# A change to a kernel

A Trainium2 kernel in raw Bass for eight cores. Each change is traced through the code before it is run; then its result is given, and at the end why.

## The inputs

From the reference program:

~~~python
kernel_name = 'mk_seq_postln_d1_jaxref_1024_2b0b7f'
~~~

The reference program's inputs, by name, type and shape, before any split over the cores:

~~~text
L0_attn_x: float32 [4, 4096, 1024]
L0_attn_W_in: float32 [1024, 3072]
L0_attn_b_in: float32 [3072]
L0_attn_k0: float32 [1, 1024, 128]
L0_attn_k1: float32 [1, 1024, 128]
L0_attn_gamma: float32 [1024]
L0_attn_beta: float32 [1024]
L0_attn_W_out: float32 [1024, 1024]
L0_attn_b_out: float32 [1024]
L0_ffn_norm1_w: float32 [1024]
L0_ffn_w1: float32 [4096, 1024]
L0_ffn_act_scale: float32 [1]
L0_ffn_act_bias: float32 [1]
L0_ffn_norm2_w: float32 [4096]
L0_ffn_w2: float32 [1024, 4096]
~~~

## The kernel

This version passes the check below. Parts that the changes do not touch are left out, as marked.

~~~python
import numpy as np
import ml_dtypes
import concourse.bass as bass
import concourse.mybir as mybir
from concourse.bass_utils import run_bass_kernel_spmd
F32 = mybir.dt.float32
BF16 = mybir.dt.bfloat16
F16 = mybir.dt.float16
F8 = mybir.dt.float8e4
OP = mybir.AluOpType
ACT = mybir.ActivationFunctionType
AX = mybir.AxisListType.X
BFnp = ml_dtypes.bfloat16
D = 1024
# ... lines 15 to 18 left out
NHALO = 2
NT = 16
NALL = NHALO + NT
NWELEM = float(HID * D)
LEAD = 8
# ... lines 24 to 49 left out
def build_nc():
# ... lines 51 to 54 left out
    x_halo = din("x_halo", [NHALO * TILE, D])
    hm = din("hm", [128, NHALO])
# ... lines 57 to 59 left out
    gamma_t = din("gamma_t", [128, 8])
    beta_t = din("beta_t", [128, 8])
    W_out = din("W_out", [D, D])
    b_out = din("b_out", [1, D])
    nw1_r = din("nw1_r", [1, D])
    w1_t = din("w1_t", [D, HID])
    as_i = din("as_i", [1, 1])
    ab_i = din("ab_i", [1, 1])
    nw2_r = din("nw2_r", [1, HID])
    w2_t = din("w2_t", [HID, D])
    phase_d = din("c_phase", [128, 896], BF16)
    out_d = nc.dram_tensor("out", [NT * TILE, D], F32, kind="ExternalOutput").ap()
    sc_w2 = nc.dram_tensor("sc_w2", [128, 16 * D], F8, kind="Internal").ap()
    sc_nw2 = nc.dram_tensor("sc_nw2", [1, HID], BF16, kind="Internal").ap()
    sc_xp = nc.dram_tensor("sc_xp", [NT * TILE, D], BF16, kind="Internal").ap()
    ar = Arena(nc)
# ... lines 76 to 82 stand in the diff
    beta_s = A("beta_s", [128, 8], F32)
    cc = A("cc", [128, 4], F32)
    asab = A("asab", [128, 2], F32)
    wsum = [A(f"wsum{i}", [128, 32], F32) for i in range(2)]
    wq = [A(f"wq{i}", [128, 4], F32) for i in range(2)]
    ln = {p: A("ln" + p, [128, 5 * NALL], F32) for p in "12"}
    stat = A("stat", [128, 8 * NT], F32)
    ch = A("ch", [128, 8 * 2 * NT], F32)
    mv3 = A("mv3", [128, 8 * NT], F32)
    bnst = A("bnst", [128, 24], F32)
# ... lines 93 to 98 left out
    Wg = [A(f"Wg{g}", [128, 8 * D], BF16) for g in range(3)]
# ... lines 100 to 102 left out
    Ktab = [[A(f"K{k}{n}", [128, D], BF16) for n in "CI"] for k in range(2)]
# ... lines 104 to 117 left out
    Pb = [A(f"Pb{i}", [128, D], BF16) for i in range(4)]
    y2 = A("y2", [128, D], BF16)
    y2T = A("y2T", [128, D], BF16)
    xpo = A("xpo", [128, D], BF16)
    lnj = A("lnj", [128, D], F8)
    kept_w = [A(f"kept{i}", [128, D], F8) for i in range(2)]
    o_stg = ar.cur
    stg = [A(f"stg{i}", [128, 1024], F32) for i in range(5)]
    ar.cur = o_wq1
    xr_head = [A(f"xrh{i}", [128, D], F32) for i in range(3)]
    v_head = [A(f"vh{i}", [128, D], BF16) for i in range(5)]
    xnT_head = [A(f"xnTh{i}", [128, D], BF16) for i in range(5)]
# ... lines 130 to 135 stand in the diff
    orow_in = A("orow_in", [1, D], BF16)
    ar.cur = o_wg
    wq2a = A("wq2a", [128, 16 * D], F8)
    wq2b = A("wq2b", [128, 16 * D], F8)
    t2f = [A(f"t2f{i}", [128, D], F32) for i in range(4)]
    ar.cur = o_kt
    r1s = [A(f"r1s{i}", [128, D], F32) for i in range(2)]
    ar.cur = o_rows
    nw1r = A("nw1r", [128, D], BF16)
    xpsq = A("xpsq", [128, D], BF16)
# ... lines 146 to 148 left out
    t1 = A("t1", [128, D], F32)
# ... lines 150 to 164 left out
    def xnT_b(j):
        return xnT_head[j] if j < 5 else xnT_own[(j - 5) % 4]
    from contextlib import ExitStack
    ctx = ExitStack()
    ps = [ctx.enter_context(nc.psum_tensor(f"ps{i}", [128, 1024], F32)) for i in range(4)]
    psT = [p.bitcast(BF16) for p in ps]
    def sem(name):
        return ctx.enter_context(nc.semaphore(name))
    def sems(name, n):
        return [sem(f"{name}{i}") for i in range(n)]
    from concourse.hw_specs import get_activation_tables
    sin_set = exp_set = None
    for _i, _funcs in enumerate(get_activation_tables(nc.m.arch).values()):
        fs = set(_funcs)
        if sin_set is None and ACT.Sin in fs:
            sin_set = _i
        if exp_set is None and {ACT.Identity, ACT.Square, ACT.Relu, ACT.Abs, ACT.Sign,
                                ACT.Ln, ACT.Exp}.issubset(fs):
            exp_set = _i
# ... lines 184 to 195 stand in the diff
    wq2b_in = sem("wq2b_in")
    ident_in, xpo_out = sem("ident_in"), sem("xpo_out")
    nw1_in, nw2_in, nw2_kept = sem("nw1_in"), sem("nw2_in"), sem("nw2_kept")
    xp_in = sems("xp_in", 3)
    out_done = sems("out_done", 2)
    row_mm, filt_mm, v_mm, x1_mm, x2_mm = (sem(n) for n in (
        "row_mm", "filt_mm", "v_mm", "x1_mm", "x2_mm"))
    f1_mm, i1_mm, f2_mm, i2_mm, o_mm, mean_mm, up_mm, down_mm = (sem(n) for n in (
        "f1_mm", "i1_mm", "f2_mm", "i2_mm", "o_mm", "mean_mm", "up_mm", "down_mm"))
    xn_turn, y2_turn, xq1_turn, xq2_turn = (sem(n) for n in (
# ... lines 206 to 211 stand in the diff
    t1_set, am1_set, m1_set, q1_set, xq1_set = (sem(n) for n in (
        "t1_set", "am1_set", "m1_set", "q1_set", "xq1_set"))
    t2_set, am2_set, acc_set, m2_set, q2_set, xq2_set = (sem(n) for n in (
        "t2_set", "am2_set", "acc_set", "m2_set", "q2_set", "xq2_set"))
    add_set, bn_set, mv_set = (sem(n) for n in ("add_set", "bn_set", "mv_set"))
    xnh_set, xnTh_set = sem("xnh_set"), sem("xnTh_set")
    sin_done, st1_set, st2_set, job_done, w2a_done = (sem(n) for n in (
        "sin_done", "st1_set", "st2_set", "job_done", "w2a_done"))
    sq1_set, rs1_set, relu_set, relu2_set, sq2_set, rs2_set = (sem(n) for n in (
        "sq1_set", "rs1_set", "relu_set", "relu2_set", "sq2_set", "rs2_set"))
    xnT_set, y2T_set, xq1T_set, xq2T_set = (sem(n) for n in (
        "xnT_set", "y2T_set", "xq1T_set", "xq2T_set"))
    st3_set, on_set = sem("st3_set"), sem("on_set")
    ones_set, xn_set, xg_set, xadd_set, xpo_set, h_set = (sem(n) for n in (
        "ones_set", "xn_set", "xg_set", "xadd_set", "xpo_set", "h_set"))
    rounded, w2_rounded = (sem(n) for n in ("rounded", "w2_rounded"))
# ... lines 228 to 233 left out
    def kept(k):
        return kept_out[k % 2], 16 * ((k - 96) // 2 + 1)
    mean_step = {8: 0, 13: 1}
    def w_piece(w, n):
        if w == 0:
            c, dc = divmod(n, 8)
            return (w1_t[dc * 128:(dc + 1) * 128, c * 1024:(c + 1) * 1024],
                    wq1[:, dc * HID + c * 1024:dc * HID + (c + 1) * 1024])
        return (w2_t[n * 128:(n + 1) * 128, :],
                (wq2a, wq2b)[n // 16][:, (n % 16) * D:(n % 16 + 1) * D])
# ... lines 244 to 254 stand in the diff
        ring += [("f2re", i - 1), ("f2im", i - 1)] if i >= 3 else []
        ring += [("o", i - 2)] if i >= 4 else []
        ring += [("x2", i - 1)] if i >= 3 else []
        ring += [("mean", mean_step[i])] if i in mean_step else []
        ring += [("t1", i + 2)] if LEAD <= i + 2 < NALL else []
        ring += [("i2", i - 1)] if i >= 3 else []
    ring += [("f2re", 17), ("f2im", 17), ("t3", 0), ("x2", 17), ("t2", 16), ("up", 0), ("i2", 17),
# ... lines 262 to 273 stand in the diff
        }[kind]
    def up_slot(t, c):
        return slot["up", c] if t == 0 else c % 2
    def down_slot(t):
        return 2 if t < NT - 1 else 0
    turns = []
    for _t in range(1, NT):
        turns += [(_t - 1, 0), (_t - 1, 1), (_t - 1, 2), (_t - 1, 3)]
        turns += [(_t + 1, None)] if _t + 1 < NT else []
    turns += [(NT - 1, c) for c in range(4)]
    def turn_half(t, c):
        return psT[3][:, D * (turns.index((t, c)) % 2):D * (turns.index((t, c)) % 2) + D]
    def xn_ready(j):
        return (xnh_set, j + 1) if j < LEAD else (xn_set, j - LEAD + 1)
    def xnT_ready(j):
        return (xnTh_set, j + 1) if j < LEAD else (xnT_set, j - LEAD + 1)
# ... lines 290 to 293 left out
    def lncol(pre, j, k):
        return ln[pre][:, 5 * j + k:5 * j + k + 1]
    def col(buf, n, t, i):
        return buf[:, n * t + i:n * t + i + 1]
    def xsrc(j):
        return x_halo[j * TILE:(j + 1) * TILE, :] if j < NHALO else \
            x_own[(j - NHALO) * TILE:(j - NHALO + 1) * TILE, :]
    def tensor_program(e):
        def pair(kind, j):
            n = ring.index((kind, j))
# ... lines 304 to 318 stand in the diff
            e.wait_ge(sin_done, 1)
            for n in range(2):
                i = pair("filt", 2 * k + n)
                for h in range(2):
                    mm = e.matmul(half(i, h), sine[:, n * 128:(n + 1) * 128],
                                  kT[k][:, h * 512:(h + 1) * 512], start=True, stop=True)
                mm.then_inc(filt_mm, 1)
        def project(kind, j, g, done):
            i = pair(kind, j)
            for h in range(2):
                for c in range(8):
                    mm = e.matmul(half(i, h), xnT_b(j)[:, c * 128:(c + 1) * 128],
                                  Wg[g][:, c * D + h * 512:c * D + (h + 1) * 512],
                                  start=(c == 0), stop=(c == 7))
            mm.then_inc(done, 1)
        def turn(half_ps, src, done):
            for c in range(8):
                mm = e.transpose(half_ps[:, c * 128:(c + 1) * 128],
                                 src[:, c * 128:(c + 1) * 128], ident[:])
            mm.then_inc(done, 1)
        def turn_xn(j):
            i = pair("t1", j)
# ... lines 341 to 343 left out
            turn(psT[i][:, 0:D], xn[j % 2], xn_turn)
        def turn_y2(j):
            i = pair("t2", j)
            e.wait_ge(y2_set, j - 1)
            turn(psT[i][:, 0:D], y2, y2_turn)
# ... lines 349 to 355 left out
        def turn_xq1(t):
            if t < 2:
                half_ps = psT[pair("t3", t)][:, 0:D]
            else:
                half_ps = turn_half(t, None)
                turn_free(t, None)
            e.wait_ge(xq1_set, t + 1)
            turn(half_ps, xq1, xq1_turn)
        def turn_xq2(t, c):
            turn_free(t, c)
            e.wait_ge(xq2_set, 4 * t + c + 1)
# ... lines 367 to 382 stand in the diff
                i = pair(kind, j)
                for h in range(2):
                    s = slice(h * 512, (h + 1) * 512)
                    e.matmul(half(i, h), wf[a], prev[:, s], start=True, stop=False)
                    mm = e.matmul(half(i, h), wf[b], cur[:, s], start=False, stop=True)
# ... lines 388 to 394 stand in the diff
            transform("f1re", "f1im", j, v_b(j - 1), v_b(j), f1_mm)
        def forward2(j):
            e.wait_ge(y1_set, j)
# ... lines 398 to 409 stand in the diff
            if j == NHALO:
                e.wait_ge(wo_in, 128)
            e.wait_ge(y2T_set, j - 1)
            for h in range(2):
                for c in range(8):
                    mm = e.matmul(half(i, h), y2T[:, c * 128:(c + 1) * 128],
                                  Wo[:, c * D + h * 512:c * D + (h + 1) * 512],
                                  start=(c == 0), stop=(c == 7))
            mm.then_inc(o_mm, 1)
        def mean(w):
            i = pair("mean", w)
            e.wait_ge(tot_set, w + 1)
            e.matmul(ps[i][:, 0:1], ones_sq[:], wq[w][:, 0:1], start=True,
                     stop=True).then_inc(mean_mm, 1)
        def up(t, c):
            u = 4 * t + c
            if t == 0:
                i = pair("up", c)
# ... lines 428 to 434 left out
            for h in range(2):
                for dc in range(8):
                    o = dc * HID + c * 1024 + h * 512
                    mm = e.matmul(half(i, h), xq1T[t % 2][:, dc * 128:(dc + 1) * 128],
                                  wq1[:, o:o + 512], start=(dc == 0), stop=(dc == 7))
            mm.then_inc(up_mm, 1)
        def down(t, c):
            i = down_slot(t)
            if c == 0:
                if t == 0:
                    e.wait_ge(*read_out(*ring_tail[2]))
                elif t < NT - 1:
# ... lines 447 to 451 left out
            elif t == 0 and c == 2:
                e.wait_ge(wq2b_in, 32)
            e.wait_ge(xq2T_set, 4 * t + c + 1)
            for h in range(2):
                for q in range(8):
                    n = c * 8 + q
                    o = (n % 16) * D + h * 512
                    mm = e.matmul(half(i, h), xq2T[c][:, q * 128:(q + 1) * 128],
                                  (wq2a, wq2b)[n // 16][:, o:o + 512],
                                  start=(c == 0 and q == 0), stop=(c == 3 and q == 7),
                                  skip_group_check=True)
            mm.then_inc(down_mm, 1)
        filters(0)
# ... lines 465 to 496 stand in the diff
                project_out(i - 2)
            if i >= 3:
                proj_x2(i - 1)
            if i in mean_step:
                mean(mean_step[i])
# ... lines 502 to 514 stand in the diff
        up(0, 2)
        turn_xq1(1)
        up(0, 3)
        project_out(17)
        for t in range(1, NT):
            up(t, 0)
            up(t, 1)
            turn_xq2(t - 1, 0)
            turn_xq2(t - 1, 1)
# ... lines 524 to 538 left out
        down(NT - 1, 0)
        turn_xq2(NT - 1, 2)
        down(NT - 1, 1)
        turn_xq2(NT - 1, 3)
        down(NT - 1, 2)
        down(NT - 1, 3)
    def vector_program(e):
        for i, val in enumerate((1e-5, 1e-8, -MAGIC)):
            e.memset(cc[:, i:i + 1], val).then_inc(cc_set, 1)
# ... lines 548 to 560 stand in the diff
                e.tensor_scalar(Ktab[k][n][:], ps[slot["filt", 2 * k + n]][:], 1.0, None,
                                OP.mult)._wait_ge(filt_mm, 2 * k + n + 1).then_inc(k_set, 1)
        def normalise(j):
            if j >= 2:
                e.wait_ge(xn_turn, j - 1)
# ... lines 566 to 582 stand in the diff
                e.tensor_scalar(v_b(j)[:], v_b(j)[:], hm_s[:, j:j + 1], None, OP.mult)._wait_ge(
                    v_raw, j + 1).then_inc(v_set, 1)
        def eval_x1(j):
# ... lines 586 to 597 stand in the diff
            if j > NHALO:
                e.wait_ge(o_mm, j - 2)
            e.tensor_scalar(y2T[:], psT[slot["t2", j]][:, 0:D], 1.0, None, OP.mult)._wait_ge(
# ... lines 601 to 610 stand in the diff
            elif j < 4:
                e.wait_ge(i1_mm, j - 1)
            else:
                e.wait_ge(i2_mm, j - 3)
            products(0, j)
        def products2(j):
            if j < 17:
                e.wait_ge(i1_mm, j + 1)
            else:
                e.wait_ge(i2_mm, 15)
            products(1, j)
        def gate1(j):
            if j >= 4:
                e.wait_ge(f2_mm, 2 * (j - 3))
            e.wait_ge(x1_set, j)
            e.tensor_tensor(y1[j % 3][:], ps[slot["i1", j]][:], x1_b[:], OP.mult)._wait_ge(
                i1_mm, j).then_inc(y1_set, 1)
        def gate2(j):
            if j > NHALO:
                e.wait_ge(y2_turn, j - 2)
            e.wait_ge(x2_set, j - 1)
            e.tensor_tensor(y2[:], ps[slot["i2", j]][:], x2_b[:], OP.mult)._wait_ge(
                i2_mm, j - 1).then_inc(y2_set, 1)
        def residual(j):
            b = xr_b(j)
            e.wait_ge(xadd_set, j - 1)
            e.scalar_tensor_tensor(b[:], b[:], 2.0, ps[slot["o", j]][:], OP.mult,
                                   OP.add)._wait_ge(o_mm, j - 1).then_inc(r_set, 1)
# ... lines 639 to 641 left out
        def mean_b(w):
            i = slot["mean", w]
            e.tensor_scalar(wq[w][:, 2:3], ps[i][:, 0:1], 1.0 / NWELEM, 1e-5, OP.mult,
# ... lines 645 to 647 left out
            e.tensor_scalar(wq[w][:, 3:4], wq[w][:, 2:3], -1.0, None,
                            OP.mult).then_inc(scale_set, 1)
        n16 = [0]
        chain_n = [0]
        def round_to(dst, src, m_col, ready, k, qs, ds):
            q = q16[n16[0] % 2]
            n16[0] += 1
            e.tensor_scalar(q[:], src, m_col, 1536.0, OP.mult, OP.add)._wait_ge(
                ready, k).then_inc(qs[0], 1)
            e.tensor_scalar(dst[:], q[:], -1536.0, None, OP.add)._wait_ge(*qs).then_inc(ds, 1)
        def scale_chain(t, pre, amax, w, rs_set, m_set):
# ... lines 659 to 661 left out
            e.tensor_scalar(c, amax, rs, 1e-5, OP.mult, OP.max)._wait_ge(
                rs_set, 2 * t + 2).then_inc(chain_set, 1)
            e.reciprocal(ic, c)._wait_ge(chain_set, n + 1).then_inc(chain_set, 1)
            e.tensor_scalar(m, ic, rs, 127.0, OP.mult, OP.mult)._wait_ge(
                chain_set, n + 2).then_inc(chain_set, 1)
            e.tensor_scalar(kk, c, wq[w][:, 2:3], 1.0 / 127.0, OP.mult, OP.mult).then_inc(m_set, 1)
        def quant1(t):
# ... lines 669 to 672 left out
            e.tensor_tensor(t1[:], xp_t[t % 3][:], nw1r[:], OP.mult)._wait_ge(
                *xp_landed(t)).then_inc(t1_set, 1)
            e.reduce_max(am, t1[:], axis=AX, apply_absolute_value=True)._wait_ge(
# ... lines 676 to 680 left out
            round_to(xq1, t1[:], col(ch, 8, 2 * t, 4), chain_set, chain_n[0],
                     (q1_set, t + 1), xq1_set)
        def eval_up(t, c):
# ... lines 684 to 686 left out
            e.tensor_tensor(t2f[c][:], t2f[c][:], nw2r[:, c * 1024:(c + 1) * 1024],
                            OP.mult)._wait_ge(sq2_set, u + 1).then_inc(t2_set, 1)
# ... lines 689 to 707 left out
        def add_stats(t):
# ... lines 709 to 714 left out
            e.scalar_tensor_tensor(o[:], ps[i][:], col(ch, 8, 2 * t + 1, 5), xp_t[t % 3][:],
                                   OP.mult, OP.add)._wait_ge(down_mm, 4 * t + 4).then_inc(
                add_set, 1)
            bs = bnst[:, 12 * (t % 2):12 * (t % 2) + 12]
            e.wait_ge(add_set, t + 1)
            for h in range(2):
                e.bn_stats(bs[:, h * 6:(h + 1) * 6],
                           o[:, h * 512:(h + 1) * 512]).then_inc(bn_set, 1)
            e.bn_aggr(mv3[:, 8 * t:8 * t + 2], bs)._wait_ge(bn_set, 2 * t + 2).then_inc(mv_set, 1)
            e.tensor_scalar(col(mv3, 8, t, 2), col(mv3, 8, t, 0), -1.0, None, OP.mult)._wait_ge(
                mv_set, 2 * t + 1).then_inc(mv_set, 1)
        normalise(0)
# ... lines 727 to 762 stand in the diff
                eval_v(i + 1)
            gate1(i)
            if i >= 3:
                products2(i - 1)
            if i == 17:
                quant1(0)
            if i >= 4:
                residual(i - 2)
            if i in mean_step:
# ... lines 772 to 808 left out
    def scalar_program(e):
# ... lines 810 to 812 left out
        def ln_stats(pre, j, n, src, done):
            nmu, sq, lnv, rs, nmr = (lncol(pre, j, k) for k in range(5))
            e.activation(lnj[:], src[:], ACT.Identity, scale=-1.0 / D, accum_out=nmu,
                         saturate=False).then_inc(done, 1)
            e.activation(lnj[:], src[:], ACT.Square, bias=nmu, accum_out=sq,
                         saturate=False)._wait_ge(done, 5 * n + 1).then_inc(done, 1)
            e.activation(lnv, sq, ACT.Ln, scale=1.0 / D, bias=eps5)._wait_ge(
                done, 5 * n + 2).then_inc(done, 1)
            e.activation(rs, lnv, ACT.Exp, scale=-0.5)._wait_ge(done, 5 * n + 3).then_inc(done, 1)
            e.activation(nmr, nmu, ACT.Identity, scale=rs)._wait_ge(
                done, 5 * n + 4).then_inc(done, 1)
        def ln1(j):
            e.wait_ge(*xr_landed(j))
            ln_stats("1", j, j, xr_b(j), st1_set)
        def ln2(j):
            e.wait_ge(r_set, j - 1)
            ln_stats("2", j, j - 2, xr_b(j), st2_set)
        def take_xnT(j):
            if j >= 9:
# ... lines 832 to 837 stand in the diff
            if t >= 2:
                e.wait_ge(up_mm, 4 * (t - 1))
            src = psT[slot["t3", t]][:, 0:D] if t < 2 else turn_half(t, None)
            e.activation(xq1T[t % 2][:], src, ACT.Identity)._wait_ge(
                xq1_turn, t + 1).then_inc(xq1T_set, 1)
        def take_xq2T(t, c):
            if t >= 1:
                e.wait_ge(down_mm, 4 * (t - 1) + c + 1)
            e.activation(xq2T[c][:], turn_half(t, c), ACT.Identity)._wait_ge(
                xq2_turn, 4 * t + c + 1).then_inc(xq2T_set, 1)
        def work(first, end):
            for k in range(first, end):
                kind, w, n = job(k)
                b = stg[k % 5]
                if kind == "sum":
                    e.activation(b[:], b[:], ACT.Abs, accum_out=wsum[w][:, n:n + 1])._wait_ge(
                        stg_in[k % 5], 16 * (k // 5 + 1)).then_inc(job_done, 1)
                else:
                    if kind == "round" and n == 0:
                        e.wait_ge(x2_mm, 4)
                        e.wait_ge(xpo_set, 1)
                    if k >= 98:
                        e.wait_ge(*kept(k - 2))
                    dst = w_piece(w, n)[1] if kind == "round" else kept_w[k % 2][:]
                    e.activation(dst, b[:], ACT.Sign, bias=nmagic,
                                 saturate=False)._wait_ge(rounded, k - 63).then_inc(job_done, 1)
        def w2_sign(n):
            if n == 0:
                e.wait_ge(v_mm, NALL)
            e.activation(w_piece(1, n)[1], stg[(NJ + n) % 5][:], ACT.Sign, bias=nmagic,
                         saturate=False)._wait_ge(w2_rounded, n + 1).then_inc(w2a_done, 1)
        def quant1(t):
# ... lines 870 to 876 left out
            e.activation(lnv, col(stat, 8, t, 0), ACT.Ln, scale=1.0 / D, bias=eps8)._wait_ge(
                sq1_set, t + 1).then_inc(rs1_set, 1)
            e.activation(rs, lnv, ACT.Exp, scale=-0.5)._wait_ge(
                rs1_set, 2 * t + 1).then_inc(rs1_set, 1)
        def relu(t, c):
# ... lines 882 to 884 left out
            if u == 0:
                e.wait_ge(P1_set, 68)
            if u == 1:
                e.wait_ge(P2_set, 64)
            if u >= 2:
                e.wait_ge(h_set, u - 1)
            e.activation(r1s[c % 2][:], ps[up_slot(t, c)][:], ACT.Relu,
                         scale=col(ch, 8, 2 * t, 5))._wait_ge(up_mm, u + 1).then_inc(relu_set, 1)
# ... lines 893 to 896 left out
        def power(t, c):
            u = 4 * t + c
            e.wait_ge(*((sq2_set, u) if u else (f1_mm, 34)))
            e.activation(sqj[:], t2f[c][:], ACT.Square, accum_out=col(ss2, 4, t, c))._wait_ge(
                h_set, u + 1).then_inc(sq2_set, 1)
        def quant2(t):
            lnv, rs = (col(ch, 8, 2 * t + 1, i) for i in (0, 1))
            e.activation(lnv, col(stat, 8, t, 2), ACT.Ln, scale=1.0 / HID, bias=eps8)._wait_ge(
                acc_set, 2 * t + 1).then_inc(rs2_set, 1)
            e.activation(rs, lnv, ACT.Exp, scale=-0.5)._wait_ge(
                rs2_set, 2 * t + 1).then_inc(rs2_set, 1)
        def norm(t):
            var, nmu, lnv, rs, nmr = (col(mv3, 8, t, i) for i in range(1, 6))
            o = out_t[t % 2]
            e.activation(lnv, var, ACT.Ln, bias=eps5)._wait_ge(mv_set, 2 * t + 1).then_inc(
                st3_set, 1)
            e.activation(rs, lnv, ACT.Exp, scale=-0.5)._wait_ge(st3_set, 3 * t + 1).then_inc(
                st3_set, 1)
            e.wait_ge(mv_set, 2 * t + 2)
            e.activation(nmr, nmu, ACT.Identity, scale=rs)._wait_ge(st3_set, 3 * t + 2).then_inc(
                st3_set, 1)
# ... lines 918 to 925 stand in the diff
        table(sin_set)
        e.activation(sine[:], phase[:], ACT.Sin, scale=float(np.float32(2.0 * np.pi / 256.0)))._wait_ge(
            phase_in, 16).then_inc(sin_done, 1)
        table(exp_set)
# ... lines 930 to 950 stand in the diff
            w2_sign(n)
        ln2(16)
        quant1(1)
        w2_sign(6)
        w2_sign(7)
        relu(0, 0)
        square(0, 0)
        w2_sign(8)
        power(0, 0)
# ... lines 960 to 1001 left out
        quant2(NT - 1)
        take_xq2T(NT - 1, 0)
        take_xq2T(NT - 1, 1)
        norm(NT - 2)
        take_xq2T(NT - 1, 2)
        take_xq2T(NT - 1, 3)
        norm(NT - 1)
    def gpsimd_program(e):
        for g in range(3):
# ... lines 1011 to 1020 stand in the diff
            e.wait_ge(xn_turn, j - 1)
            e.tensor_scalar(xn[j % 2][:], xr_b(j)[:], lncol("1", j, 3), lncol("1", j, 4), OP.mult,
                            OP.add)._wait_ge(st1_set, 5 * (j + 1)).then_inc(xn_set, 1)
        def normalise2(j):
            if j > NHALO:
# ... lines 1026 to 1046 stand in the diff
            for k in range(first, end):
                kind, w, n = job(k)
                b = stg[k % 5]
                if kind != "sum":
                    if n in (0, 16):
                        e.wait_ge(scale_set, 3 * w + 3)
                    e.tensor_scalar(b[:], b[:], wq[w][:, 1:2], MAGIC, OP.mult, OP.add)._wait_ge(
                        stg_in[k % 5], 16 * (k // 5 + 1)).then_inc(rounded, 1)
        def affine(t, c):
            u = 4 * t + c
            if t >= 1:
                e.wait_ge(q2_set, u - 3)
            else:
                e.wait_ge(x2_mm, 16)
            e.tensor_scalar(t2f[c][:], r1s[c % 2][:], asab[:, 0:1], asab[:, 1:2], OP.mult,
                            OP.add)._wait_ge(relu2_set, u + 1).then_inc(h_set, 1)
        def w2_round(n):
            k = NJ + n
            b = stg[k % 5]
            if n == 0:
                e.wait_ge(scale_set, 6)
            e.wait_ge(stg_in[k % 5], 16 * (k // 5 + 1))
# ... lines 1069 to 1082 stand in the diff
            if i == 17:
                e.wait_ge(v_raw, NALL)
                e.dma_start(out=nw1r[:], in_=nw1_r[0, :].partition_broadcast(128)).then_inc(nw1_in, 16)
# ... lines 1086 to 1101 stand in the diff
        w2_round(7)
        normalise2(16)
        w2_round(8)
        affine(0, 0)
        w2_round(9)
        w2_round(10)
        affine(0, 1)
        w2_round(11)
        w2_round(12)
        affine(0, 2)
# ... lines 1112 to 1119 left out
    def sync_program(e):
# ... lines 1121 to 1124 left out
        def xp_store(j):
            e.wait_ge(xpo_set, j - 1)
            e.dma_start(out=sc_xp[(j - NHALO) * TILE:(j - NHALO + 1) * TILE, :],
# ... lines 1128 to 1130 left out
        def xp_load(t):
            if t == 0:
                e.wait_ge(xpo_set, 12)
            elif t < 3:
# ... lines 1135 to 1140 left out
        def load(k):
            w, n = job(k)[1:] if k < NJ else (1, k - NJ)
            e.dma_start(out=stg[k % 5][:], in_=w_piece(w, n)[0]).then_inc(stg_in[k % 5], 16)
        def work(first, end):
            for k in range(first, end):
                e.wait_ge(job_done, k + 1)
                if k >= 96:
                    e.dma_start(out=sc_w2[:, (k - 96) * D:(k - 95) * D],
                                in_=kept_w[k % 2][:]).then_inc(kept_out[k % 2], 16)
                load(k + 5)
        def wq2b_load(h):
            if h == 0:
                e.wait_ge(x1_mm, NALL - 1)
# ... lines 1154 to 1157 left out
        def w2_next(first, end):
            for n in range(first, end):
                e.wait_ge(w2a_done, n + 1)
                load(NJ + n + 5)
        def store(t):
            e.wait_ge(on_set, t + 1)
            e.dma_start(out=out_d[t * TILE:(t + 1) * TILE, :], in_=out_t[t % 2][:]).then_inc(
                out_done[t % 2], 16)
        e.dma_start(out=phase[:], in_=phase_d[:, 0:768]).then_inc(phase_in, 16)
        xload(0)
        kT_load(0)
# ... lines 1169 to 1180 stand in the diff
            mid = (first + end) // 2
            work(first, mid)
            if 9 <= i + 3 < NALL:
                xload(i + 3)
            if i >= 5:
                xp_store(i - 3)
            if i == 16:
                xp_load(0)
            work(mid, end)
        e.wait_ge(f1_mm, 34)
# ... lines 1191 to 1229 left out
def kernel(L0_attn_x, L0_attn_W_in, L0_attn_b_in, L0_attn_k0, L0_attn_k1,
# ... lines 1231 to 1237 left out
    shared = {
# ... lines 1239 to 1242 left out
        "gamma_t": np.ascontiguousarray(
            np.asarray(L0_attn_gamma, np.float32).reshape(8, 128).T),
        "beta_t": np.ascontiguousarray(
            np.asarray(L0_attn_beta, np.float32).reshape(8, 128).T),
        "W_out": np.ascontiguousarray(np.asarray(L0_attn_W_out, np.float32)),
        "b_out": np.ascontiguousarray(np.asarray(L0_attn_b_out, np.float32)).reshape(1, D),
# ... lines 1249 to 1256 left out
    zeros_halo = np.zeros((NHALO * TILE, D), np.float32)
    hm0 = np.zeros((128, NHALO), np.float32)
    hm1 = np.ones((128, NHALO), np.float32)
    in_maps = []
    for core in range(8):
# ... lines 1262 to 1268 left out
        else:
            m["x_halo"] = np.ascontiguousarray(x[b, s - NHALO * TILE:s])
# ... lines 1271 to 1274 left out
    for core in range(8):
# ... lines 1276 to 1279 left out
~~~

## The check

Each version is built for the chip and then run in the instruction-level simulator with its race detector on. The run must end, and the outputs must be finite and agree with the reference within bounds. A version can fail by a data race, a semaphore race, a deadlock, NaN or inf, wrong values, a read of memory that it has not written, or a refusal by the build. The simulator fills memory that was never written with NaN and refuses most reads of bytes that still belong to an earlier tile. The race detector takes semaphore waits and drains, with what follows from them, as order. Queue order serves between TensorE's matmuls and transposes, except in the row-tile case below; on another engine it does not order a compute instruction's write after an earlier compute instruction's read, whatever the distance. It also counts as data races, when nothing orders them, two engines on one PSUM bank and 32-partition quadrant, reads included; two matmuls from different row tiles of one tiling mode into one bank and quadrant; and two Pool instructions in which different Q7 cores both read or both write the same 16 partitions, the cores being counted from each operand's start partition. A wait on an engine's compute instruction covers its earlier compute instructions. Most reads of SBUF or PSUM bytes last written under another tensor's name are refused, padding included.

## Change 1, to the kernel above

~~~diff
--- before.py
+++ after.py
@@ -76,7 +76,7 @@
     A = ar.alloc
     ones_sq = A("ones_sq", [128, 128], F32)
     ones_row = A("ones_row", [1, 128], BF16)
-    trig = A("trig", [128, 7 * 128], BF16)
+    trig = A("trig", [128, 6 * 128], BF16)
     ident = A("ident", [128, 128], BF16)
     hm_s = A("hm_s", [128, NHALO], F32)
     gamma_s = A("gamma_s", [128, 8], F32)
@@ -130,6 +130,7 @@
     ar.cur = o_wo
     phase = A("phase", [128, 768], BF16)
     sine = A("sine", [128, 768], F32)
+    beta_b = A("beta_b", [128, D], BF16)
     ar.cur = o_stg
     kT = [A(f"kT{i}", [128, D], F32) for i in range(2)]
     row_in = A("row_in", [1, OPROJ], BF16)
@@ -184,12 +185,14 @@
     MAGIC = 12582912.0
     eps5, eps8, nmagic = (cc[:, i:i + 1] for i in range(3))
     wf = {n: trig[:, i * 128:(i + 1) * 128]
-          for i, n in enumerate(("f1a", "f2a", "f1b", "f2b", "i1", "i2", "ni1"))}
+          for i, n in enumerate(("f1a", "f2a", "f1b", "f2b", "i1", "i2"))}
     def half(i, h):
         return ps[i][:, h * 512:(h + 1) * 512]
     xr_in = sems("xr_in", 9)
     phase_in, row_ld, small_in, kT_in = sem("phase_in"), sem("row_ld"), sem("small_in"), sems("kT_in", 2)
-    win_in = sems("win_in", 3)
+    wv_in, win_in = sems("wv_in", 8), sems("win_in", 3)
+    gb_in, orow_ld = sem("gb_in"), sem("orow_ld")
+    beta_set, beta_mm, wg_set = sem("beta_set"), sem("beta_mm"), sems("wg_set", 3)
     wo_in = sem("wo_in")
     stg_in = sems("stg_in", 5)
     kept_out = sems("kept_out", 2)
@@ -206,6 +209,8 @@
         "xn_turn", "y2_turn", "xq1_turn", "xq2_turn"))
     cc_set, row_set, trig_set, k_set, v_raw, v_set = (sem(n) for n in (
         "cc_set", "row_set", "trig_set", "k_set", "v_raw", "v_set"))
+    G1_set, G2_set = sem("G1_set"), sem("G2_set")
+    re1_set, re2_set = sem("re1_set"), sem("re2_set")
     x1_set, x2_set, P1_set, P2_set, y1_set, y2_set, r_set = (sem(n) for n in (
         "x1_set", "x2_set", "P1_set", "P2_set", "y1_set", "y2_set", "r_set"))
     tot_set, scale_set, chain_set = (sem(n) for n in ("tot_set", "scale_set", "chain_set"))
@@ -244,11 +249,11 @@
     def has_v(i):
         return LEAD - 1 <= i and i + 1 < NALL
     ring = [("filt", 0), ("filt", 1), ("t1", 0), ("filt", 2), ("filt", 3), ("t1", 1), ("row", 0),
-            ("v", 0), ("t1", 2), ("v", 1), ("row", 1), ("t1", 3), ("v", 2), ("row", 2), ("t1", 4),
-            ("v", 3), ("row", 3), ("t1", 5), ("v", 4), ("t1", 6), ("v", 5), ("t1", 7), ("v", 6),
-            ("v", 7)]
+            ("v", 0), ("t1", 2), ("v", 1), ("t1", 3), ("row", 3), ("v", 2), ("t1", 4), ("v", 3),
+            ("t1", 5), ("v", 4), ("t1", 6), ("v", 5), ("t1", 7), ("v", 6), ("row", 1), ("v", 7)]
     for i in range(1, NALL):
         ring += [("f1re", i), ("f1im", i), ("x1", i)]
+        ring += [("row", 2)] if i == 2 else []
         ring += [("t2", i - 2)] if i >= 4 else []
         ring += [("v", i + 1)] if has_v(i) else []
         ring += [("i1", i)]
@@ -262,12 +267,13 @@
              ("o", 16), ("up", 1), ("t2", 17), ("up", 2), ("t3", 1), ("up", 3), ("o", 17)]
     slot = {use: n % 4 for n, use in enumerate(ring)}
     ring_tail = {slot[use]: use for use in ring[-4:]}
+    row_nth = {0: 1, 3: 2, 1: 3, 2: 4}
     def read_out(kind, j):
         return {
-            "row": (row_set, j + 1), "filt": (k_set, j + 1), "v": (v_raw, j + 1),
+            "row": (row_set, row_nth.get(j, 0)), "filt": (k_set, j + 1), "v": (v_raw, j + 1),
             "x1": (x1_set, j), "x2": (x2_set, j - 1),
-            "f1re": (P1_set, 4 * j - 2), "f1im": (P1_set, 4 * j),
-            "f2re": (P2_set, 4 * j - 6), "f2im": (P2_set, 4 * j - 4),
+            "f1re": (re1_set, j), "f1im": (P1_set, 4 * j),
+            "f2re": (re2_set, j - 1), "f2im": (P2_set, 4 * j - 4),
             "i1": (y1_set, j), "i2": (y2_set, j - 1), "o": (r_set, j - 1),
             "mean": (scale_set, 3 * j + 1), "up": (relu_set, j + 1),
             "t1": xnT_ready(j), "t2": (y2T_set, j - 1), "t3": (xq1T_set, j + 1),
@@ -304,15 +310,33 @@
             if n >= 4:
                 e.wait_ge(*read_out(*ring[n - 4]))
             return slot[kind, j]
-        def row(g):
+        def row_beta(g):
             i = pair("row", g)
             if g == 0:
+                e.wait_ge(beta_set, 1)
+            else:
+                e.wait_ge(win_in[g], 128)
+            for c in range(8):
+                if g == 0:
+                    e.wait_ge(wv_in[c], 16)
+                for h in range(2):
+                    mm = e.matmul(half(i, h), beta_b[:, c * 128:(c + 1) * 128],
+                                  Wg[g][:, c * D + h * 512:c * D + (h + 1) * 512],
+                                  start=(c == 0), stop=False)
+                mm.then_inc(beta_mm, 1)
+        def row_bias(g):
+            if g == 3:
+                i = pair("row", g)
+                e.wait_ge(orow_ld, 16)
+            else:
+                i = slot["row", g]
+            if g == 0:
                 e.wait_ge(ones_set, 2)
-                e.wait_ge(row_ld, 32)
+                e.wait_ge(row_ld, 16)
             for h in range(2):
                 src = row_in[:, g * D + h * 512:g * D + (h + 1) * 512] if g < 3 else \
                     orow_in[:, h * 512:(h + 1) * 512]
-                mm = e.matmul(half(i, h), ones_row[:], src, start=True, stop=True)
+                mm = e.matmul(half(i, h), ones_row[:], src, start=(g == 3), stop=True)
             mm.then_inc(row_mm, 1)
         def filters(k):
             e.wait_ge(kT_in[k], 16)
@@ -367,16 +391,16 @@
             turn(turn_half(t, c), xq2o[c], xq2_turn)
         def proj_v(j):
             if j == 0:
-                e.wait_ge(win_in[0], 128)
-            e.wait_ge(xg_set, j + 1)
+                e.wait_ge(wg_set[0], 8)
+            e.wait_ge(*xnT_ready(j))
             project("v", j, 0, v_mm)
         def proj_x1(j):
             if j == 1:
-                e.wait_ge(win_in[1], 128)
+                e.wait_ge(wg_set[1], 8)
             project("x1", j, 1, x1_mm)
         def proj_x2(j):
             if j == NHALO:
-                e.wait_ge(win_in[2], 128)
+                e.wait_ge(wg_set[2], 8)
             project("x2", j, 2, x2_mm)
         def transform(re, im, j, prev, cur, done):
             for kind, a, b in ((re, "f1a", "f1b"), (im, "f2a", "f2b")):
@@ -388,7 +412,7 @@
                 mm.then_inc(done, 1)
         def forward1(j):
             if j == 1:
-                e.wait_ge(trig_set, 3)
+                e.wait_ge(trig_set, 2)
                 e.wait_ge(v_set, 2)
             else:
                 e.wait_ge(v_raw, j + 1)
@@ -398,12 +422,12 @@
             transform("f2re", "f2im", j, y1[(j - 1) % 3], y1[j % 3], f2_mm)
         def inverse(kind, j, ready, n, done):
             i = pair(kind, j)
-            for k, w in enumerate(("i1", "i2", "ni1", "i2")):
+            for k, w in enumerate(("i1", "i2")):
                 e.wait_ge(ready, n + k + 1)
                 for h in range(2):
                     s = slice(h * 512, (h + 1) * 512)
                     mm = e.matmul(half(i, h), wf[w], Pb[k][:, s], start=(k == 0),
-                                  stop=(k == 3), skip_group_check=True)
+                                  stop=(k == 1), skip_group_check=True)
             mm.then_inc(done, 1)
         def project_out(j):
             i = pair("o", j)
@@ -465,32 +489,36 @@
         turn_xn(0)
         filters(1)
         turn_xn(1)
-        row(0)
+        row_beta(0)
         proj_v(0)
         turn_xn(2)
+        row_bias(0)
         proj_v(1)
-        row(1)
         turn_xn(3)
+        row_bias(3)
         proj_v(2)
-        row(2)
         turn_xn(4)
         proj_v(3)
-        row(3)
         turn_xn(5)
         proj_v(4)
         turn_xn(6)
         proj_v(5)
         turn_xn(7)
         proj_v(6)
+        row_beta(1)
+        row_bias(1)
         proj_v(7)
         for i in range(1, NALL):
             forward1(i)
             proj_x1(i)
+            if i == 2:
+                row_beta(2)
+                row_bias(2)
             if i >= 4:
                 turn_y2(i - 2)
             if has_v(i):
                 proj_v(i + 1)
-            inverse("i1", i, P1_set, 4 * (i - 1), i1_mm)
+            inverse("i1", i, G1_set, 2 * (i - 1), i1_mm)
             if i >= 3:
                 forward2(i - 1)
             if i >= 4:
@@ -502,13 +530,13 @@
             if LEAD <= i + 2 < NALL:
                 turn_xn(i + 2)
             if i >= 3:
-                inverse("i2", i - 1, P2_set, 4 * (i - 3), i2_mm)
+                inverse("i2", i - 1, G2_set, 2 * (i - 3), i2_mm)
         forward2(17)
         turn_xq1(0)
         proj_x2(17)
         turn_y2(16)
         up(0, 0)
-        inverse("i2", 17, P2_set, 60, i2_mm)
+        inverse("i2", 17, G2_set, 30, i2_mm)
         project_out(16)
         up(0, 1)
         turn_y2(17)
@@ -548,13 +576,20 @@
         def row(g):
             dst, scale = (brow[g], 1.0) if g < 3 else (bo, 0.5)
             e.tensor_scalar(dst[:], ps[slot["row", g]][:], scale, None, OP.mult)._wait_ge(
-                row_mm, g + 1).then_inc(row_set, 1)
+                row_mm, row_nth[g]).then_inc(row_set, 1)
+        def beta_cols():
+            e.tensor_scalar(beta_b[:].rearrange("p (c r) -> p c r", c=8),
+                            beta_s[:].unsqueeze(2).to_broadcast([128, 8, 128]), 1.0, None,
+                            OP.mult)._wait_ge(gb_in, 32).then_inc(beta_set, 1)
+        def scale_wv():
+            for c in range(8):
+                w = Wg[0][:, c * D:(c + 1) * D]
+                e.tensor_scalar(w, w, gamma_s[:, c:c + 1], None, OP.mult)._wait_ge(
+                    beta_mm, c + 1).then_inc(wg_set[0], 1)
         def tables():
             e.tensor_scalar(trig[:, 0:512], sine[:, 0:512], 1.0, None, OP.mult)._wait_ge(
                 sin_done, 1).then_inc(trig_set, 1)
             e.tensor_scalar(trig[:, 512:768], sine[:, 512:768], 1.0 / 128.0, None,
-                            OP.mult).then_inc(trig_set, 1)
-            e.tensor_scalar(trig[:, 768:896], sine[:, 512:640], -1.0 / 128.0, None,
                             OP.mult).then_inc(trig_set, 1)
         def filters(k):
             for n in range(2):
@@ -566,17 +601,14 @@
             e.tensor_scalar(xn[j % 2][:], xr_b(j)[:], lncol("1", j, 3), lncol("1", j, 4), OP.mult,
                             OP.add)._wait_ge(st1_set, 5 * (j + 1)).then_inc(xnh_set, 1)
         def take_xnT(j):
-            if j == 0:
-                e.wait_ge(small_in, 80)
-            e.tensor_tensor(xnT_b(j)[:].rearrange("p (c r) -> p c r", c=8),
-                            psT[slot["t1", j]][:, 0:D].rearrange("p (c r) -> p c r", c=8),
-                            gamma_s[:].unsqueeze(2).to_broadcast([128, 8, 128]),
-                            OP.mult)._wait_ge(xn_turn, j + 1).then_inc(xnTh_set, 1)
+            e.tensor_scalar(xnT_b(j)[:], psT[slot["t1", j]][:, 0:D], 1.0, None, OP.mult)._wait_ge(
+                xn_turn, j + 1).then_inc(xnTh_set, 1)
         def eval_v(j):
             if j >= LEAD:
                 e.wait_ge(f1_mm, 2 * (j - 2))
             if j == 0:
                 e.wait_ge(row_set, 1)
+                e.wait_ge(small_in, 48)
             e.tensor_tensor(v_b(j)[:], ps[slot["v", j]][:], brow[0][:], OP.add)._wait_ge(
                 v_mm, j + 1).then_inc(v_raw, 1)
             if j < NHALO:
@@ -586,12 +618,14 @@
             if j >= 2:
                 e.wait_ge(y1_set, j - 1)
             if j == 1:
-                e.wait_ge(row_set, 4)
+                e.wait_ge(row_set, 3)
             e.tensor_tensor(x1_b[:], ps[slot["x1", j]][:], brow[1][:], OP.add)._wait_ge(
                 x1_mm, j).then_inc(x1_set, 1)
         def eval_x2(j):
             if j >= 3:
                 e.wait_ge(y2_set, j - 2)
+            else:
+                e.wait_ge(row_set, 4)
             e.tensor_tensor(x2_b[:], ps[slot["x2", j]][:], brow[2][:], OP.add)._wait_ge(
                 x2_mm, j - 1).then_inc(x2_set, 1)
         def take_y2T(j):
@@ -601,10 +635,17 @@
                 y2_turn, j - 1).then_inc(y2T_set, 1)
         def products(k, j):
             n, mm, done = ((j, f1_mm, P1_set), (j - 1, f2_mm, P2_set))[k]
-            for m, (part, tab) in enumerate(((0, 0), (0, 1), (1, 1), (1, 0))):
-                i = slot["f%d%s" % (k + 1, ("re", "im")[part]), j]
-                e.tensor_tensor(Pb[m][:], ps[i][:], Ktab[k][tab][:], OP.mult)._wait_ge(
-                    mm, 2 * n - 1 + part).then_inc(done, 1)
+            copied, summed = ((re1_set, G1_set), (re2_set, G2_set))[k]
+            C, I = Ktab[k]
+            im = ps[slot["f%dim" % (k + 1), j]]
+            e.tensor_tensor(Pb[2][:], im[:], I[:], OP.mult)._wait_ge(mm, 2 * n).then_inc(done, 1)
+            e.tensor_tensor(Pb[1][:], Pb[0][:], I[:], OP.mult)._wait_ge(copied, n).then_inc(done, 1)
+            e.tensor_tensor(Pb[0][:], Pb[0][:], C[:], OP.mult).then_inc(done, 1)
+            e.tensor_tensor(Pb[3][:], im[:], C[:], OP.mult).then_inc(done, 1)
+            e.tensor_tensor(Pb[0][:], Pb[0][:], Pb[2][:], OP.subtract)._wait_ge(
+                done, 4 * n - 1).then_inc(summed, 1)
+            e.tensor_tensor(Pb[1][:], Pb[1][:], Pb[3][:], OP.add)._wait_ge(
+                done, 4 * n).then_inc(summed, 1)
         def products1(j):
             if j == 1:
                 e.wait_ge(k_set, 4)
@@ -727,36 +768,39 @@
         filters(0)
         take_xnT(0)
         normalise(1)
+        beta_cols()
         filters(1)
         take_xnT(1)
         normalise(2)
-        tables()
+        scale_wv()
+        take_xnT(2)
+        normalise(3)
         row(0)
         eval_v(0)
-        take_xnT(2)
-        normalise(3)
+        tables()
+        take_xnT(3)
+        row(3)
         eval_v(1)
+        normalise(4)
+        take_xnT(4)
+        eval_v(2)
+        normalise(5)
+        take_xnT(5)
+        eval_v(3)
+        normalise(6)
+        take_xnT(6)
+        eval_v(4)
+        normalise(7)
+        take_xnT(7)
+        eval_v(5)
+        eval_v(6)
         row(1)
-        take_xnT(3)
-        normalise(4)
-        eval_v(2)
-        row(2)
-        take_xnT(4)
-        normalise(5)
-        eval_v(3)
-        row(3)
-        take_xnT(5)
-        normalise(6)
-        eval_v(4)
-        take_xnT(6)
-        normalise(7)
-        eval_v(5)
-        take_xnT(7)
-        eval_v(6)
         eval_v(7)
         for i in range(1, NALL):
             products1(i)
             eval_x1(i)
+            if i == 2:
+                row(2)
             if i >= 4:
                 take_y2T(i - 2)
             if has_v(i):
@@ -832,6 +876,25 @@
                 e.wait_ge(x2_mm, j - 5)
             e.activation(xnT_b(j)[:], psT[slot["t1", j]][:, 0:D], ACT.Identity)._wait_ge(
                 xn_turn, j + 1).then_inc(xnT_set, 1)
+        def scale_w(g):
+            for c in range(8):
+                w = Wg[g][:, c * D:(c + 1) * D]
+                e.activation(w, w, ACT.Identity, scale=gamma_s[:, c:c + 1])._wait_ge(
+                    beta_mm, 8 * g + c + 1).then_inc(wg_set[g], 1)
+        def copy_re1(j):
+            if 2 <= j < 4:
+                e.wait_ge(i1_mm, j - 1)
+            elif j >= 4:
+                e.wait_ge(i2_mm, j - 3)
+            e.activation(Pb[0][:], ps[slot["f1re", j]][:], ACT.Identity)._wait_ge(
+                f1_mm, 2 * j - 1).then_inc(re1_set, 1)
+        def copy_re2(j):
+            if j < 17:
+                e.wait_ge(i1_mm, j + 1)
+            else:
+                e.wait_ge(i2_mm, 15)
+            e.activation(Pb[0][:], ps[slot["f2re", j]][:], ACT.Identity)._wait_ge(
+                f2_mm, 2 * j - 3).then_inc(re2_set, 1)
         def take_xq1T(t):
             if t == 0:
                 e.wait_ge(xpo_set, 13)
@@ -918,8 +981,8 @@
             e.activation(o[:], o[:], ACT.Identity, bias=nmr, scale=rs)._wait_ge(
                 st3_set, 3 * t + 3).then_inc(on_set, 1)
         e.dma_start(out=ident[:], in_=phase_d[:, 768:896]).then_inc(ident_in, 16)
-        e.dma_start(out=gamma_s[:], in_=gamma_t).then_inc(small_in, 16)
-        e.dma_start(out=beta_s[:], in_=beta_t).then_inc(small_in, 16)
+        e.dma_start(out=gamma_s[:], in_=gamma_t).then_inc(gb_in, 16)
+        e.dma_start(out=beta_s[:], in_=beta_t).then_inc(gb_in, 16)
         e.dma_start(out=hm_s[:], in_=hm).then_inc(small_in, 16)
         e.dma_start(out=asab[:, 0:1], in_=as_i[0, :].partition_broadcast(128)).then_inc(small_in, 16)
         e.dma_start(out=asab[:, 1:2], in_=ab_i[0, :].partition_broadcast(128)).then_inc(small_in, 16)
@@ -930,21 +993,29 @@
         e.wait_ge(cc_set, 3)
         for j in range(LEAD):
             ln1(j)
+        scale_w(1)
+        copy_re1(1)
+        copy_re1(2)
+        scale_w(2)
         for i in range(3, NALL):
             first, end = jobs_of(i)
+            copy_re1(i)
             if i >= 5:
                 ln2(i - 3)
             if i == 17:
                 quant1(0)
+            mid = (first + end) // 2
+            work(first, mid)
+            copy_re2(i - 1)
+            if i == 17:
                 for n in range(3):
                     w2_sign(n)
-            mid = (first + end) // 2
-            work(first, mid)
             if LEAD <= i + 2 < NALL:
                 ln1(i + 2)
             work(mid, end)
             if LEAD <= i + 2 < NALL:
                 take_xnT(i + 2)
+        copy_re2(17)
         take_xq1T(0)
         ln2(15)
         for n in range(3, 6):
@@ -1011,10 +1082,10 @@
             for c in range(8):
                 e.dma_start(out=Wg[g][:, c * D:(c + 1) * D],
                             in_=W_in[c * 128:(c + 1) * 128, g * D:(g + 1) * D]).then_inc(
-                    win_in[g], 16)
+                    wv_in[c] if g == 0 else win_in[g], 16)
             if g == 0:
                 e.dma_start(out=row_in[:], in_=b_in).then_inc(row_ld, 16)
-                e.dma_start(out=orow_in[:], in_=b_out).then_inc(row_ld, 16)
+                e.dma_start(out=orow_in[:], in_=b_out).then_inc(orow_ld, 16)
                 e.memset(ones_row[:], 1.0).then_inc(ones_set, 1)
                 e.memset(ones_sq[:], 1.0).then_inc(ones_set, 1)
         def normalise1(j):
@@ -1026,21 +1097,9 @@
                 e.wait_ge(xpo_out, 16 * (j - 2))
             e.tensor_scalar(xpo[:], xr_b(j)[:], lncol("2", j, 3), lncol("2", j, 4), OP.mult,
                             OP.add)._wait_ge(st2_set, 5 * (j - 1)).then_inc(xpo_set, 1)
-        def beta_head(j):
-            if j == 0:
-                e.wait_ge(small_in, 80)
-            s = xnT_b(j)[:].rearrange("p (c r) -> p c r", c=8)
-            e.tensor_tensor(s, s, beta_s[:].unsqueeze(2).to_broadcast([128, 8, 128]),
-                            OP.add)._wait_ge(*xnT_ready(j)).then_inc(xg_set, 1)
-        def gamma_beta(j):
-            e.wait_ge(*xnT_ready(j))
-            for c in range(8):
-                s = xnT_b(j)[:, c * 128:(c + 1) * 128]
-                op = e.tensor_scalar(s, s, gamma_s[:, c:c + 1], beta_s[:, c:c + 1], OP.mult, OP.add)
-            op.then_inc(xg_set, 1)
         def xadd(j):
             if j == NHALO:
-                e.wait_ge(row_set, 4)
+                e.wait_ge(row_set, 2)
             b = xr_b(j)
             e.tensor_tensor(b[:], b[:], bo[:], OP.add)._wait_ge(*xn_ready(j)).then_inc(xadd_set, 1)
         def work(first, end):
@@ -1069,14 +1128,11 @@
             e.tensor_scalar(b[:], b[:], wq[1][:, 1:2], MAGIC, OP.mult, OP.add).then_inc(
                 w2_rounded, 1)
         e.dma_start(out=sc_nw2, in_=nw2_r).then_inc(nw2_kept, 16)
-        for j in range(LEAD):
-            beta_head(j)
         e.wait_ge(filt_mm, 4)
         for c in range(8):
             e.dma_start(out=Wo[:, c * D:(c + 1) * D],
                         in_=W_out[c * 128:(c + 1) * 128, :]).then_inc(wo_in, 16)
-        for j in range(NHALO, 6):
-            xadd(j)
+        xadd(NHALO)
         for i in range(3, NALL):
             first, end = jobs_of(i)
             mid = (first + end) // 2
@@ -1086,16 +1142,12 @@
                 for n in range(5):
                     w2_round(n)
             work(first, mid)
-            if LEAD <= i + 1 < NALL:
-                gamma_beta(i + 1)
             if i >= 5:
                 normalise2(i - 3)
             work(mid, end)
-            if i + 3 >= 6 and i + 3 <= LEAD - 1:
-                xadd(i + 3)
+            xadd(i)
             if LEAD <= i + 2 < NALL:
                 normalise1(i + 2)
-                xadd(i + 2)
         w2_round(5)
         normalise2(15)
         w2_round(6)
@@ -1169,12 +1221,15 @@
         kT_load(1)
         xload(1)
         xload(2)
-        e.wait_ge(win_in[0], 128)
+        for c in range(8):
+            e.wait_ge(wv_in[c], 16)
         for j in range(3, 9):
             xload(j)
+        e.wait_ge(filt_mm, 4)
+        load(0)
+        load(1)
         e.wait_ge(row_mm, 4)
-        e.wait_ge(filt_mm, 4)
-        for k in range(5):
+        for k in range(2, 5):
             load(k)
         for i in range(3, NALL):
             first, end = jobs_of(i)
~~~

### Trace

1. The hunks, in order.
- `trig` shrinks to 6*128 and `ni1` goes. `beta_b` [128, D] BF16 is placed after `phase` and `sine` from `ar.cur = o_wo`.
- New semaphores: `wv_in` x8, `gb_in`, `orow_ld`, `beta_set`, `beta_mm`, `wg_set` x3, `G1_set`, `G2_set`, `re1_set`, `re2_set`.
- `ring` moves the rows; `row_nth` and `read_out` follow.
- TensorE: `row_beta`/`row_bias`, the `wg_set` waits, and `inverse` with two terms.
- VectorE: `beta_cols`, `scale_wv`, a plain `take_xnT`, and a new `products` working in place on `Pb[0]`.
- ScalarE: `scale_w`, `copy_re1`, `copy_re2`, and `w2_sign` moved.
- GpSimd: `beta_head` and `gamma_beta` removed, `xadd` rescheduled.
- Sync: `load(0)` and `load(1)` come before the `row_mm` wait.

2. `trig`: the names use columns 0 to 767, and `tables` writes 0:512 and 512:768. `trig_set` reaches 2, matching `e.wait_ge(trig_set, 2)`. This closes.

3. Ring head: indices 6 `row 0` (slot 2), 7 `v 0` (3), 8 `t1 2` (0), 9 `v 1` (1), 10 `t1 3` (2), 11 `row 3` (3), ..., 21 `row 1` (1), 22 `v 7` (2). Does slot 2 stay open across `row_beta(0)`, `proj_v(0)`, `turn_xn(2)` and `row_bias(0)`? Its next user is index 10, which waits for `(row_set, 1)`, and that comes after `row_bias(0)`. The two matmul halves each fill one bank, started at c=0 and stopped by the bias. The group is intact.

4. Does the prologue deadlock? VectorE's `scale_wv` needs `beta_mm` 1..8. Those need `wv_in`, `beta_set` and the read-out of `t1 0`, all earlier on VectorE or from DMA. `take_xnT(2)` needs `turn_xn(2)`, which follows `proj_v(0)`, which needs `wg_set[0]` at 8 and `xnTh_set` at 1, both earlier. `row(0)` needs `row_mm` 1, issued before `proj_v(1)`. `row(3)` needs `row_mm` 2, after `turn_xn(3)`. `row(1)` needs `row_mm` 3, after `proj_v(6)`, whose input is `take_xnT(6)`. On ScalarE, `scale_w(1)` waits for `beta_mm` 9..16 and precedes `copy_re1(1)`, while `forward1(1)` does not need it. `row 2` sits at index 30 and waits for `y1_set` 1, given by `gate1(1)`. No cycle appears in the printed lines.

5. `gamma_s` on ScalarE: `beta_mm` follows `beta_set`, which follows `gb_in` at 32, so both small loads have landed. `small_in` falls from 80 to 48 for three remaining DMAs. Counts agree.

6. Staging: `kT` occupies `stg[0]` and `stg[1]` bytes (4096 each), `row_in` 8192..14335 and `orow_in` 14336..16383. `load(0)` and `load(1)` wait for `filt_mm` 4; loads 2 to 4 wait for `row_mm` 4. This placement is sound.

7. `Pb[0]` between ScalarE and TensorE: `copy_re1(2)` waits for `i1_mm` 1, `copy_re1(3)` for 2, `copy_re2(2)` for 3, `copy_re1(4)` for `i2_mm` 1, `copy_re2(16)` for `i1_mm` 17, and `copy_re2(17)` for `i2_mm` 15, which is i2 of 16. Each is the inverse directly before it on TensorE, so the buffer is free of its previous matmul readers.

8. `products` itself, first trip k=0, j=1, n=1. The second instruction is `e.tensor_tensor(Pb[1][:], Pb[0][:], I[:], OP.mult)._wait_ge(copied, n)`, which reads `Pb[0]`. The third is `e.tensor_tensor(Pb[0][:], Pb[0][:], C[:], OP.mult).then_inc(done, 1)`, which writes `Pb[0]`. Does anything order that write after the earlier read? The third instruction carries no wait, and nothing stands between the two. `copied` at 1 covers only the ScalarE copy. The check states that queue order on an engine other than TensorE does not order a compute instruction's write after an earlier compute instruction's read, at any distance. The wait `done, 4 * n - 1` comes only on the later subtract. The unchanged code does carry such a wait in a like place: `eval_x1` waits for VectorE's own `y1_set` before rewriting `x1_b`. So this pair is unordered, at every j from 1 to 17 and in both values of k, on every schedule.

9. The rest of `products`: the subtract waits for `done` 4n-1, which covers the instructions writing `Pb[2]` and `Pb[0]`. The add waits for 4n, which covers `Pb[3]` and `Pb[1]`. `summed` reaches 2n, and `inverse` waits for n0+k+1 with n0 = 2(i-1). For `f1im`, P1_set 4j covers both reads of `im`. These close.

10. `beta_b`'s home: after `phase` (1536 B) and `sine` (3072 B) it covers bytes 4608..6655 from `o_wo`. The definitions of `o_wo` and `Wo` are left out; if `o_wo` is the start of `Wo`, as the name says, columns c=2 and c=3 of the `Wo` load lie over it. That load waits only for `e.wait_ge(filt_mm, 4)`. In the old version the loop `beta_head(j)` stood between, waiting up to `xnTh_set` 8, which follows `tables` on VectorE. With that loop gone, `tables` reading `sine` and `row_beta(0..2)` reading `beta_b` have no order against the `Wo` DMA. No wait here holds the load back until those reads are done. This would be a second unordered access; it rests on an unprinted line.

11. `xadd`: `xadd(2)` comes before the loop and `xadd(i)` at iteration i, while `residual(i - 2)` waits for `xadd_set` i-3. `bo` is ready at `row_set` 2, as `row(3)` is second. In order.

12. Weighing: the write to `Pb[0]` after the neighbouring VectorE read is unordered on every schedule and begins at `products1(1)`. The `Wo` overlay agrees in kind, and may show first. No deadlock or build refusal was found. The forecast is a data race.

Verdict before the run: it fails with a data race (chance of passing: 4 in 100).

### Result

The version failed with a data race.

~~~text
RaceCondition: Single-core race (core 0)
WRITE(Wo_68) without proper synchronization with prior op READ(beta_b_127) which is PE instruction #26, but this WRITE is only synchronized with PE instructions through #16. The current op is SDMA packets on SWDGE queue 0 (qPoolDynamic) engines 0,1,2,3,4,5,6,7,8,9,10,11,12,13,14,15 (#29 on engine 0).
Prior Instruction I-634 :  PE Matmult out=[dt.float32@ps2_set+512:[[1024, 128], [1, 512]]] in=[dt.bfloat16@Wg0_65_set+512:[[8192, 128], [1, 512]], dt.bfloat16@beta_b_127_set:[[1024, 128], [1, 128]]] start_tensor_calc=True stop_tensor_calc=False tile_size=(128, 128) tile_position=(0, 0)  update:S[beta_mm]++1
Current Instruction I-8235 :  PL DMACopy out=[dt.bfloat16@Wo_68_set+2048:[[8192, 128], [1, 1024]]] in=[dt.float32@W_out_set+262144:[[1024, 128], [1, 1024]]] queue=qPoolDynamic mode=Copy oob_is_err=True cce_op=AluOpType.bypass single_packet=False ant_dge_precooked=False  update:S[wo_in]+=16
~~~

## Trying a fix

Step 10 found this: Pool's I-8235 writes Wo from +2048 (c=2) over beta_b, which PE #26 (I-634) reads; its order reaches only #16. A wait for beta_mm 24 covers every row_beta. Step 8's Pb[0] write needs done 4n-2, and is mended too.

~~~diff
--- before.py
+++ after.py
@@ -641,5 +641,6 @@
             e.tensor_tensor(Pb[2][:], im[:], I[:], OP.mult)._wait_ge(mm, 2 * n).then_inc(done, 1)
             e.tensor_tensor(Pb[1][:], Pb[0][:], I[:], OP.mult)._wait_ge(copied, n).then_inc(done, 1)
-            e.tensor_tensor(Pb[0][:], Pb[0][:], C[:], OP.mult).then_inc(done, 1)
+            e.tensor_tensor(Pb[0][:], Pb[0][:], C[:], OP.mult)._wait_ge(
+                done, 4 * n - 2).then_inc(done, 1)
             e.tensor_tensor(Pb[3][:], im[:], C[:], OP.mult).then_inc(done, 1)
             e.tensor_tensor(Pb[0][:], Pb[0][:], Pb[2][:], OP.subtract)._wait_ge(
@@ -1129,5 +1130,5 @@
                 w2_rounded, 1)
         e.dma_start(out=sc_nw2, in_=nw2_r).then_inc(nw2_kept, 16)
-        e.wait_ge(filt_mm, 4)
+        e.wait_ge(beta_mm, 24)
         for c in range(8):
             e.dma_start(out=Wo[:, c * D:(c + 1) * D],
~~~

Count 24 follows all beta_b reads, the filters, and forward1(1), whose trig_set wait covers the reads of sine. The TensorE path to row_beta(2) needs nothing Pool issues later, and Wo is first read at i = 4, so no cycle arises. Each products call has raised done to 4n-2 before its third instruction. The remaining risk is another hidden fault around the moved row work or in left-out lines. Chance of passing: 80 in 100.

The patched version passed the check.

The pass confirms that the patch cures the reported overlay: `beta_mm` at 24 follows every read of `beta_b`. The patched version was not run on a chip. All eight `Wo` pieces now wait, though by step 10's layout only c = 0 to 3 lie over `phase`, `sine` and `beta_b`. The wait for `done` at 4n-2 orders the `Pb[0]` pair of step 8, which the failing message does not name. No printed run tests either hunk alone, so none shows whether the check would report that pair.

## Why change 1 failed

A write into reused space has to be ordered after the last read under the earlier name; the rule is the check's, which takes waits with what follows from them as order. Before the change `beta_b` did not exist, and the loop `beta_head(j)` held the `Wo` load until VectorE was past `tables`, the last reader of `sine`.

The Trainium skill's DMA page says that a DMA engine does not wait on semaphores itself: any wait is made by the issuing sequencer before dispatch. On a chip the load could overwrite beta before the matmuls read it, so harm is possible there.

The trace in hindsight. The outcome was right, but step 12 ranked first a pair that the message does not name; step 10 held the reported one as second, resting on the unprinted `o_wo`, which the message now settles.

Step 8's pair has no wait between its read and its write, and the check's rule as printed does not take VectorE's queue as their order. No printed run names the pair, and the patched version's pass cannot test it, since it adds a wait there. Step 8's "at every j from 1 to 17 and in both values of k" is too wide: `products(1, j)` runs only for j from 2 to 17.

Step 10's doubt about `sine` was sound, though no run names that pair; the patched version orders it through `forward1(1)`, whose `trig_set` wait precedes `row_beta(2)` on TensorE.

To carry over. When a change deletes a block of instructions and places a new tile in reused space, list the waits the block carried and check that the next writer of that space still waits for every reader of the tiles that lay there, the new one included.
